# A change to a kernel

A Trainium2 kernel in raw Bass. Each change is traced through the code before it is run; then its result is given, and at the end why.

## The inputs

From the reference program:

~~~python
kernel_name = 'mk_decoder_preln_d4_seqx_r4_a9b01e'
~~~

The reference program's inputs, by name, type and shape:

~~~text
x: float32 [16, 112, 256]
ctx_768: float32 [16, 375, 192]
mask_BxS2_bf1: bool [16, 375]
L0_attn_mu_x: float32 [256]
L0_attn_W_x1: float32 [160, 256]
L0_attn_W_x2: float32 [256, 160]
L0_attn_x_bias: float32 [5, 256]
L0_attn_W_r: float32 [128, 256]
L0_attn_W_k: float32 [128, 256]
L0_attn_W_v: float32 [256, 256]
L0_attn_W_g: float32 [256, 256]
L0_attn_A_w: float32 [64, 256]
L0_attn_B_w: float32 [128, 64]
L0_attn_b_w: float32 [128]
L0_attn_bonus: float32 [4, 32]
L0_attn_gn_weight: float32 [256]
L0_attn_gn_bias: float32 [256]
L0_attn_W_o: float32 [256, 256]
L0_xattn_Wq: float32 [256, 256]
L0_xattn_bq: float32 [256]
L0_xattn_Wk: float32 [192, 256]
L0_xattn_bk: float32 [256]
L0_xattn_Wv: float32 [192, 256]
L0_xattn_bv: float32 [256]
L0_xattn_Wo: float32 [256, 256]
L0_xattn_bo: float32 [256]
L0_ffn_router_w: float32 [256, 8]
L0_ffn_w1: float32 [256, 1024]
L0_ffn_b1: float32 [1024]
L0_ffn_w2: float32 [1024, 256]
L0_ffn_b2: float32 [256]
L1_attn_pre_norm_w: float32 [256]
L1_attn_in_proj_w: float32 [768, 256]
L1_attn_short_w: float32 [768, 1, 3]
L1_attn_short_b: float32 [768]
L1_attn_log_poles: float32 [256, 16, 1]
L1_attn_residues: float32 [256, 16]
L1_attn_D_skip: float32 [256]
L1_attn_out_proj_w: float32 [256, 256]
L1_attn_post_norm_w: float32 [256]
L1_attn_l1_w: float32 [672, 256]
L1_attn_l2_w: float32 [672, 256]
L1_attn_l3_w: float32 [256, 672]
L1_xattn_Wq: float32 [256, 512]
L1_xattn_Wk: float32 [192, 512]
L1_xattn_Wv: float32 [192, 512]
L1_xattn_Wo: float32 [512, 256]
L1_xattn_bo: float32 [256]
L1_ffn_W1: float32 [8, 256, 1024]
L1_ffn_b1: float32 [8, 1024]
L1_ffn_W2: float32 [8, 512, 256]
L1_ffn_b2: float32 [8, 256]
L1_ffn_Wr: float32 [256, 8]
L1_ffn_br: float32 [8]
L2_attn_qkv_w: float32 [768, 256]
L2_attn_qkv_b: float32 [768]
L2_attn_kn_g: float32 [16]
L2_attn_kn_b: float32 [16]
L2_attn_vn_g: float32 [16]
L2_attn_vn_b: float32 [16]
L2_attn_temperature: float32 [16, 1, 1]
L2_attn_attn_bias: float32 [16, 16, 16]
L2_attn_p1_w: float32 [256, 256]
L2_attn_p1_b: float32 [256]
L2_attn_p2_w: float32 [256, 256]
L2_attn_p2_b: float32 [256]
L2_xattn_Wq: float32 [256, 256]
L2_xattn_Wk: float32 [192, 256]
L2_xattn_Wv: float32 [192, 256]
L2_xattn_Wo: float32 [256, 256]
L2_ffn_w_gate: float32 [8, 256]
L2_ffn_W1: float32 [8, 256, 1024]
L2_ffn_b1: float32 [8, 1024]
L2_ffn_W2: float32 [8, 1024, 256]
L2_ffn_b2: float32 [8, 256]
L3_attn_Wq: float32 [256, 256]
L3_attn_bq: float32 [256]
L3_attn_Wk: float32 [256, 256]
L3_attn_bk: float32 [256]
L3_attn_Wv: float32 [256, 256]
L3_attn_bv: float32 [256]
L3_attn_Wo: float32 [256, 256]
L3_attn_bo: float32 [256]
L3_attn_head_mask: float32 [16]
L3_xattn_Wq: float32 [256, 256]
L3_xattn_bq: float32 [256]
L3_xattn_Wk: float32 [256, 192]
L3_xattn_bk: float32 [256]
L3_xattn_Wv: float32 [256, 192]
L3_xattn_bv: float32 [256]
L3_ffn_w_gate: float32 [256, 16]
L3_ffn_w_noise: float32 [256, 16]
L3_ffn_W1: float32 [16, 256, 512]
L3_ffn_b1: float32 [16, 512]
L3_ffn_W2: float32 [16, 512, 256]
L3_ffn_b2: float32 [16, 256]
~~~

## The kernel

This version passes the check below. Parts that the changes do not touch are left out, as marked.

~~~python
from contextlib import ExitStack
import numpy as np
import concourse.bass as bass
from concourse import mybir
F32 = mybir.dt.float32
U8 = mybir.dt.uint8
ACT = mybir.ActivationFunctionType
ALU = mybir.AluOpType
AX = mybir.AxisListType
T, B, D = 112, 16, 256
N = T * B
S2, CD = 375, 192
# ... lines 13 to 15 left out
KP = 128
KW, KN = 125, 3
CR = CD // 2
# ... lines 19 to 24 left out
    def __init__(self, sem, base=HEAD):
        self.sem, self.base = sem, base
    def at(self, n):
        return self.sem, self.base + n
# ... lines 29 to 33 left out
    def link(self, ins):
        ins.then_inc(self.counter.sem, 1)
        self.n += 1
        self.eng.wait_ge(*self.counter.at(self.start + self.n))
# ... lines 38 to 49 left out
class Core:
    def __init__(self, nc, ctx):
        self.nc, self.signals, self.tiles = nc, {}, 0
        self.X = ctx.enter_context(nc.sbuf_tensor("X", [T, B * D], F32))
        self.XT = ctx.enter_context(nc.sbuf_tensor("XT", [KP, 2, N], F32))
        self.ident = ctx.enter_context(nc.sbuf_tensor("ident", [KP, KP], F32))
        self.ps = ctx.enter_context(nc.psum_tensor("ps", [KP, 8, 512], F32))
# ... lines 57 to 94 left out
        off, p, cols = layout[field]
# ... lines 96 to 99 left out
def layer_norm(k, pack=None, keep=None, rms_w=None, source=None, plain=True, ahead=None,
               meanwhile=None):
    nc = k.nc
    src = source if source is not None else k.X
    with ExitStack() as ctx:
# ... lines 105 to 110 left out
        half = sb("ln_half", [T, B])
# ... lines 112 to 114 left out
        HB = B // 2
# ... lines 116 to 214 left out
def feed_forward(k, name, dram, layout, experts, rows, hidden, gated, act_fn, gates=None, src=None):
    nc = k.nc
    src = k.XT if src is None else src
# ... lines 218 to 223 left out
    with ExitStack() as ctx:
# ... lines 225 to 247 left out
        with nc.Block(no_gpsimd_drain=True) as block:
# ... lines 249 to 260 left out
            def _(pe):
                for t, s, h, e, g in steps(pe):
                    turn = e // 2 if isinstance(e, int) else None
                    pe.wait_ge(*w_in[s].at(16 * (e // 2 + 1) if turn is not None else 8 * (e - s) + 16))
                    for m in range(hidden):
# ... lines 266 to 269 left out
                        for half in range(2 if gated else 1):
                            bank = 2 * (m % 2) + half if gated else m % ring
# ... lines 272 to 288 left out
            def _(act):
                for t, s, h, e, g in steps(act):
                    if gated:
                        for m in range(hidden):
                            act.wait_ge(*up.at(t * hidden + m + 1))
                            act.wait_ge(*used.at(t * hidden + m - 1))
                            act.activation(first[:, m % 2, :], k.ps[0:rows, 2 * (m % 2), 0:GT], act_fn,
                                           bias=b1[s][:, m:m + 1] if b1 else 0.0).then_inc(acted.sem, 1)
                    else:
                        act.wait_ge(*down.at(t - 1))
                        for m in range(hidden):
                            act.wait_ge(*up.at(t * hidden + m + 1))
                            act.activation(hT[:, h, m, :], k.ps[0:rows, m % ring, 0:GT], act_fn,
                                           bias=b1[s][:, m:m + 1] if b1 else 0.0).then_inc(acted.sem, 1)
# ... lines 303 to 328 left out
def router(k, E, w, bias, gates, mode):
    nc = k.nc
    with ExitStack() as ctx:
# ... lines 332 to 343 left out
        with nc.Block(no_gpsimd_drain=True) as block:
# ... lines 345 to 364 left out
            def _(act):
                k.table(act, ACT.Identity)
                with act.Fori(0, G // 2) as i:
                    for u in range(2):
                        act.wait_ge(*mm.at(2 * i + u + 1))
                        act.wait_ge(*tr.at(2 * i + u - 1))
                        act.activation(lt[:, u, :], k.ps[0:E, u, 0:GT], ACT.Identity,
                                       bias=bias if bias is not None else 0.0).then_inc(ev.sem, 1)
# ... lines 373 to 458 left out
    layer_norm(k, pack=(tile, dram, lay["_total"]))
# ... lines 460 to 462 left out
        E = lay["router"][2] // 2
# ... lines 464 to 471 left out
    E = len(logits)
# ... lines 473 to 517 left out
KT = 128
# ... lines 519 to 523 left out
        self.tiles = token_tiles(E)
# ... lines 525 to 625 left out
def expert_tiles(k, route, name, weights, layout, rows_in, rows_out, hidden, gated, act_fn):
# ... lines 627 to 629 left out
    turned = (2 if gated else 1) * hidden
    wide = turned * KP
    halves = wide // 512
    assert halves == 2 and NT % 2 == 1
    with ExitStack() as ctx:
# ... lines 635 to 651 left out
        with nc.Block(no_gpsimd_drain=True) as block:
            @block.sync
            def _(sp):
                def load(t, u):
                    sp.dma_start(xs[:, u, :], rows_in[bass.ds(t * KT, KT), :]).then_inc(x_in[u].sem, 16)
                def store(t, u):
                    sp.wait_ge(*s["rg_y"].at(t + 1))
                    sp.dma_start(rows_out[bass.ds(t * KT, KT), :], y[:, u, :]).then_inc(y_out[u].sem, 16)
# ... lines 660 to 675 left out
            def _(pe):
# ... lines 677 to 683 left out
                def first_product(t, u):
                    e = expert(mybir.EngineType.PE, t)
                    pe.wait_ge(*s["rg_xT"].at(t + 1))
                    for half in range(2):
                        pe.wait_ge(*s["rg_hs"].at(2 * t + half - 1))
# ... lines 689 to 702 left out
                def turn_hidden(t, u):
                    for half in range(2):
                        pe.wait_ge(*s["rg_hs"].at(2 * t + half + 1))
                        pe.wait_ge(*s["rg_first" if gated and half == 0 else "rg_hT"].at(t))
# ... lines 707 to 723 left out
            def _(act):
                def copy_tokens(t, u):
                    act.wait_ge(*s["rg_turned"].at(t + 1))
                    act.wait_ge(*s["rg_up"].at(2 * (t - 1)))
                    act.activation(xT[:, u, :, :], chunks(k.ps[:, 4 + u, 0:2 * KT], 2), ACT.Copy).then_inc(
                        s["rg_xT"].sem, 1)
                def step(t, u):
# ... lines 731 to 737 left out
                    for m in range(hidden):
                        if m == 4:
                            act.wait_ge(*s["rg_ut"].at(2 * t + 2))
                        last = act.activation(first[:, m, :] if gated else hT[:, u, m, :],
                                              k.ps[:, 2 + m // 4, (m % 4) * KT:(m % 4 + 1) * KT], act_fn,
                                              bias=weights[:, bass.ds(e * total + (ob + m), 1)])
# ... lines 744 to 747 left out
            def _(v):
# ... lines 749 to 752 left out
                def step(t, u):
                    v.wait_ge(*s["rg_ut"].at(2 * t))
                    for half in range(2):
                        v.wait_ge(*s["rg_up"].at(2 * t + half + 1))
                        v.tensor_copy(hs[:, half * 512:(half + 1) * 512], k.ps[:, half, 0:512]).then_inc(
# ... lines 758 to 803 left out
    E = spec["experts"]
# ... lines 805 to 816 left out
    layer_norm(k, pack=(tile, dram, lay["_total"]), keep=xn, ahead=load_experts)
# ... lines 818 to 829 left out
def context_attention(k, ctx, name, packs, H, dh, mask=False, clamp=False):
# ... lines 831 to 833 left out
    pack = {f: p(f) for f in lay if f != "_total"}
    C = H * dh // KP
    HD = H * dh
    wq, wk, wv = (chunks(pack[f], 2) for f in ("wq", "wk", "wv"))
    wo = chunks(pack["wo"], C)
    R = max(dh, 32)
    E = R // dh
    W = KP // R
    UB = H // W
    U = 2 * UB
    TURNS = B // 2
# ... lines 845 to 850 stand in the diff
    KT = sb("kT", [KP, 2, C, S2])
    V = sb("v", [KW, 2, KN, HD // R, R + (E - 1) * dh])
    qm = sb("qm", [KP, 2, E, C, T])
    bqs = sb("bqs", [KP, E * C])
    sa = sb("sa", [T, 2, W, S2]) if first_pass else None
    P = sb("p", [T, 4, W, S2])
    PT = sb("pT", [KW, 4, KN, W, T])
    oT = sb("oT", [KP, 2, C, T])
    ng, rs, ri = (sb(n, [T, 4, W]) for n in ("ng", "rs", "ri"))
    mu8 = sb("mu8", [T, B * S2], U8) if mask else None
    mb = sb("mb", [T, 2, S2]) if mask else None
    s = k.signals
# ... lines 863 to 870 stand in the diff
        if mask:
            sp.dma_start(mu8[:, :], k.aps["in_mask"].rearrange("(a b) n -> a (b n)", a=1)
                         .broadcast_to([T, B * S2])).then_inc(s["x_in"].sem, 16)
# ... lines 874 to 880 stand in the diff
            g.wait_ge(*s["pack_in"].at(32))
            for e in range(E):
                ch.link(g.tensor_tensor(bqs[:, e * C:(e + 1) * C], pack["bq"],
                                        pack["qs"][:, e:e + 1].broadcast_to([KP, C]), ALU.mult))
# ... lines 885 to 893 stand in the diff
                  (3, "c"): ("V", 2)}
    by_vector = ("K", "Q", "V", "O")
    TURN, OUT = 2, 3
# ... lines 897 to 911 stand in the diff
        if (p, at) not in places:
# ... lines 913 to 921 stand in the diff
        for n in range(U):
            step(0, n, True, False)
        with eng.Fori(1, TURNS - 1) as i:
            for n in range(U):
                step(i, n, False, False)
        for n in range(U + TAIL):
            step(TURNS - 1, n, False, True)
    def heads(m):
# ... lines 930 to 935 left out
    def turned(t):
        return k.ps[0:KW, 4 + t % 2, 0:W * T]
    with nc.Block(no_gpsimd_drain=True) as block:
        @block.sync
        def _(sp):
            for b in (2, 3):
                sp.wait_ge(*job_mm.at(prepared(b - 2, J_V)))
                load_context(sp, b, b % 2)
            with sp.Fori(2, TURNS) as i:
                for u in range(2):
                    sp.wait_ge(*job_mm.at(prepared(i * 2 + u - 2, J_V)))
                    load_context(sp, i * 2 + u, u)
        @block.gpsimd
        def _(g):
# ... lines 950 to 953 left out
            with g.Fori(0, TURNS) as i:
                for m in range(U):
                    g.wait_ge(*s["ri_done"].at(i * U + m + 1))
                    g.tensor_tensor(P[:, m % 4, :, :], P[:, m % 4, :, :],
                                    ri[:, m % 4, :].unsqueeze(2).broadcast_to([T, W, S2]),
                                    ALU.mult).then_inc(s["prob_done"].sem, 1)
# ... lines 960 to 966 stand in the diff
                        last = pe.matmul(k.ps[:, bank, 0:S2], wk[0:kr, kc, c * KP:(c + 1) * KP],
                                         src[0:kr, u, kc, :], start=(kc == 0), stop=(kc == 1))
                elif kind == "Q":
                    for c in range(C):
                        for kc in range(2):
                            last = pe.matmul(k.ps[:, bank, c * T:(c + 1) * T], wq[:, kc, c * KP:(c + 1) * KP],
                                             k.XT[:, kc, bass.ds(b * T, T)], start=(kc == 0), stop=(kc == 1))
                else:
                    for kc in range(2):
                        rows = kr + kc
                        last = pe.matmul(k.ps[0:KW, bank, 0:HD], src[0:rows, u, kc, c * KW:(c + 1) * KW],
                                         wv[0:rows, kc, :], start=(kc == 0), stop=(kc == 1))
                last.then_inc(job_mm.sem, 1)
            def job(i, n, at, first, last_turn):
                what = place(i, n, at, first, last_turn)
                if what is None:
# ... lines 983 to 988 stand in the diff
                pe.wait_ge(*s["ot_ev"].at(b - 1))
                for c in range(C):
                    last = pe.matmul(k.ps[0:T, 6, 0:D], oT[:, u, c, :], wo[:, c, :], start=(c == 0),
                                     stop=(c == C - 1))
                last.then_inc(job_mm.sem, 1)
            def turn_over(i, m, parts, first):
# ... lines 995 to 1005 left out
            def step(i, n, first, last_turn):
                if W == 2:
                    job(i, n, "a", first, last_turn)
                if n < U:
                    b, u, p = batch_of(i, n)
                    if p == 0:
                        pe.wait_ge(*job_out.at(prepared(b, J_Q)))
# ... lines 1013 to 1029 left out
                else:
                    job(i, n, "b", first, last_turn)
                    turn_over(i, n - TURN, (0, 1), first)
                    job(i, n, "c", first, last_turn)
                m = n - OUT
                if m < U and m % E == E - 1 and not (first and m < 0):
                    b, u, p = batch_of(i, m)
# ... lines 1037 to 1042 stand in the diff
                        for kc in range(KN):
                            for j in strips:
                                last = pe.matmul(k.ps[j * R:j * R + R, 7, c * T:(c + 1) * T],
                                                 V[:, u, kc, c * W + j, e * dh:e * dh + R],
                                                 PT[:, q % 4, kc, j, :], start=(kc == 0 and e == 0),
                                                 stop=(kc == KN - 1 and e == E - 1))
                    last.then_inc(s["pv_mm"].sem, 1)
                if W == 2:
                    turn_over(i, n - TURN, (2,), first)
# ... lines 1052 to 1059 stand in the diff
            def step(i, n, first, last_turn):
                b, u, p = batch_of(i, n)
                if p == OUT and not (first and n < UB):
                    act.wait_ge(*s["pv_mm"].at(b * (UB // E)))
                    act.wait_ge(*job_mm.at(job_count(b - 1, J_OUT)))
                    act.activation(oT[:, 1 - u, :, :], chunks(k.ps[:, 7, 0:C * T], C), ACT.Copy).then_inc(
                        s["ot_ev"].sem, 1)
# ... lines 1067 to 1070 left out
            def store_turned(i, m, parts, first):
                if m >= U or (first and m < 0):
                    return
                for kc in parts:
                    t = m * KN + kc
                    if kc == 0:
                        act.wait_ge(*s["pv_mm"].at(i * (U // E) + (m - 4) // E + 1))
# ... lines 1078 to 1090 left out
                                              scale=-1.0 if mask else 1.0, accum_out=rs[:, n % 4, j:j + 1])
                    if h == HALVES - 1:
                        last.then_inc(s["exp_done"].sem, 1)
            k.table(act, ACT.Exp)
            stream(act, step)
        @block.vector
        def _(v):
# ... lines 1098 to 1105 stand in the diff
                    else:
                        last = v.tensor_copy(KT[:, u, c, :], k.ps[:, bank, 0:S2])
                elif kind == "Q":
                    at = chunks(k.ps[:, bank, 0:C * T], C)
                    for e in range(E):
                        by = pack["qs"][:, e:e + 1] if E > 1 else scale
                        if "bq" in pack:
                            last = v.scalar_tensor_tensor(
                                qm[:, u, e, :, :], at, by,
                                bqs[:, e * C:(e + 1) * C].unsqueeze(2).broadcast_to([KP, C, T]), ALU.mult, ALU.add)
# ... lines 1116 to 1129 stand in the diff
                if what is None or what[0] not in by_vector:
                    return
                kind, c, b, u, count = what
# ... lines 1133 to 1138 stand in the diff
                else:
                    v.wait_ge(*s["sc_mm"].at(b * UB))
                store(kind, c, 1 - u, 6)
            def share(i, m, first):
                if m < U and not (first and m < 0):
                    v.wait_ge(*s["exp_done"].at(i * U + m + 1))
                    v.reciprocal(ri[:, m % 4, :], rs[:, m % 4, :]).then_inc(s["ri_done"].sem, 1)
            def step(i, n, first, last_turn):
# ... lines 1147 to 1176 left out
                job(i, n, "b", first, last_turn)
                job(i, n, "c", first, last_turn)
                if mask and p == UB // 2 and not (last_turn and n >= UB):
                    spread_mask(b + 1, 1 - u)
            if mask:
                v.wait_ge(*s["x_in"].at(16))
                spread_mask(0, 0)
# ... lines 1184 to 1190 stand in the diff
    units = TURNS * U
    k.advance(sc_mm=units, sc_read=units if clamp else 0, max_done=units * HALVES, exp_done=units, ri_done=units,
              prob_done=units, pt_mm=units * KN, pt_ev_a=units * KN, pv_mm=units // E, ot_ev=B, job_mm=B * JN, job_out=B * JN,
              x_in=16 if mask else 0, mask_done=B if mask else 0, ctx_in0=TURNS * 16, ctx_in1=TURNS * 16,
              pool_step=1 if "bo" in pack else 0)
def self_attention(k, ctx, name, packs):
    nc, s = k.nc, k.signals
    lay, dram = packs[name]
    tile, p = pack_tile(k, ctx, name + "_pack", lay)
    wq, wk, wv, wo = (chunks(p(n), 2) for n in ("wq", "wk", "wv", "wo"))
    sb = lambda n, sh: k.tile(ctx, name + "_" + n, sh, F32)
    UH, U, TURNS = 8, 4, B // 2
    TURN, OUT = 2, 3
    xs = sb("xs", [KP, 2, 2, T])
    KT = sb("kT", [KP, 2, 2, T])
    qm = sb("qm", [KP, 2, 2, 2, T])
    bqs = sb("bqs", [KP, 4])
    V = sb("v", [T, 2, 8, 48])
# ... lines 1209 to 1212 left out
    job_mm, job_out = s["job_mm"], s["job_out"]
    def constants(g):
        ch = Chain(g, s["pool_step"])
# ... lines 1216 to 1221 left out
    layer_norm(k, pack=(tile, dram, lay["_total"]), meanwhile=constants)
    k.advance(pool_step=3)
    QK, VJ, OJ = range(3)
    def job_count(b, j):
        if isinstance(b, int) and b < 2:
            return 2 * b + 2 + j
        if isinstance(b, int) and b >= B - 1:
            return 2 * B - 1 + b if j == OJ else 3 * B - 3
        return 3 * b + j
    def before(b):
        return 2 * B - 2 + b if isinstance(b, int) and b >= B else 3 * b - 1
    def batch_of(i, n):
        return 2 * i + n // 2, (n // 2) % 2, n % 2
# ... lines 1235 to 1245 left out
    with nc.Block(no_gpsimd_drain=True) as block:
# ... lines 1247 to 1258 left out
        def _(pe):
# ... lines 1260 to 1273 left out
            def output(b, u):
                pe.wait_ge(*s["ot_ev"].at(b + 1))
# ... lines 1276 to 1278 left out
            def step(i, n, first, last_turn):
                b, u, h = batch_of(i, n)
                if n < U:
                    if h == 0:
                        pe.wait_ge(*job_out.at(b + 1 if first and b < 2 else 3 * b - 2))
# ... lines 1284 to 1291 left out
                if h == 0 and not (last_turn and n >= 2):
                    pe.wait_ge(*job_out.at(job_count(b, QK) - 1))
                    queries_and_keys(b + 1)
                if h == 1 and n < U:
                    pe.wait_ge(*job_out.at(job_count(b, VJ) - 1))
# ... lines 1297 to 1307 left out
                if m % 2 == 1 and m < U and not (first and m < 0):
                    pe.wait_ge(*s["pt_ev_a"].at(2 * (i * U + m + 1)))
                    pe.wait_ge(*job_out.at(before(b)))
                    pe.wait_ge(*s["ot_ev"].at(b - 2))
# ... lines 1312 to 1318 left out
                    last.then_inc(s["pv_mm"].sem, 1)
                if h == 1 and not first:
                    pe.wait_ge(*job_out.at(job_count(b, OJ) - 1))
# ... lines 1322 to 1325 left out
        def _(act):
            def step(i, n, first, last_turn):
                if n < U:
                    act.wait_ge(*s["max_done"].at(i * U + n + 1))
                    act.wait_ge(*s["pt_mm"].at(2 * (i * U + n - 3)))
                    for jj in range(2):
                        for q in range(4):
                            r = 4 * jj + q
                            last = act.activation(P[:, n, r, :], scores(n)[:, jj, q, :], ACT.Exp,
                                                  bias=ng[:, n, r:r + 1], accum_out=rs[:, n, r:r + 1])
                    last.then_inc(s["exp_done"].sem, 1)
                m = n - TURN
                if m < U and not (first and m < 0):
                    act.wait_ge(*s["pv_mm"].at(i * 2 + (m - 4) // 2 + 1))
# ... lines 1340 to 1346 left out
        def _(v):
            def copy_tokens(b, u):
                v.wait_ge(*job_mm.at(job_count(b - 2, VJ) if not isinstance(b, int) or b > 1 else 0))
                v.tensor_copy(xs[:, u, :, :], k.XT[:, :, bass.ds(b * T, T)]).then_inc(s["xs_copied"].sem, 1)
            def store_queries_and_keys(b, u):
# ... lines 1352 to 1357 left out
                v.tensor_tensor(KT[:, u, :, :], at[:, 2:4, :], p("bk").unsqueeze(2).broadcast_to([KP, 2, T]),
                                ALU.add).then_inc(job_out.sem, 1)
# ... lines 1360 to 1363 left out
            def step(i, n, first, last_turn):
                b, u, h = batch_of(i, n)
                if h == 1 and not first:
                    v.wait_ge(*s["pv_mm"].at(b - 1))
                    v.tensor_tensor(oT[:, u, :, :], chunks(k.ps[:, 7, 0:2 * T], 2),
                                    p("hm").unsqueeze(2).broadcast_to([KP, 2, T]), ALU.mult).then_inc(
                                        s["ot_ev"].sem, 1)
# ... lines 1371 to 1375 left out
                if h == 0 and not (last_turn and n >= 2):
                    v.wait_ge(*job_mm.at(job_count(b, QK)))
                    store_queries_and_keys(b + 1, 1 - u)
                    copy_tokens(b + 1, 1 - u)
                if h == 1 and n < U:
                    v.wait_ge(*job_mm.at(job_count(b, VJ)))
                    v.wait_ge(*s["pv_mm"].at(b - 1))
                    v.tensor_tensor(out_columns(V[:, u, :, :]),
                                    k.ps[0:T, 6, 0:D].rearrange("p (g e d) -> p g e d", e=2, d=16),
                                    p("bv")[0:T, :].rearrange("p (g e d) -> p g e d", e=2, d=16),
                                    ALU.add).then_inc(job_out.sem, 1)
                if h == 1 and not first:
                    v.wait_ge(*job_mm.at(job_count(b, OJ)))
                    v.tensor_tensor(k.x(b - 2), k.ps[0:T, 6, 0:D], k.x(b - 2), ALU.add).then_inc(job_out.sem, 1)
# ... lines 1390 to 1397 left out
ATTENTION = {
# ... lines 1399 to 1403 left out
    return np.repeat(np.eye(KP // dh, dtype=np.float32), dh, axis=0)
def with_bias_row(w, bias):
    out = np.zeros((CR + 1, 2, w.shape[1]), np.float32)
    out[:CR] = w.reshape(2, CR, -1).transpose(1, 0, 2)
    if bias is not None:
        out[CR, 1] = bias
# ... lines 1410 to 1418 stand in the diff
    for n in ("bq", "bk"):
        if n in w:
            f[n] = columns(w[n])
    if "bo" in w:
        f["bo"] = on_rows(w["bo"])
    return {name: packed(f)}
# ... lines 1425 to 1427 left out
    f.update(bq=columns(w["bq"]), bk=columns(w["bk"]), bv=on_rows(w["bv"]), bo=on_rows(w["bo"]),
             hm=columns(np.repeat(w["head_mask"], 16)), qs=parity_scale(16))
    return {name: packed(f)}
def sub_l3_xattn(k, ctx, name, packs):
# ... lines 1432 to 1434 left out
    wq, wk, wv = (chunks(p(n), 2) for n in ("wq", "wk", "wv"))
# ... lines 1436 to 1438 left out
    src = sb("src", [CR + 1, 2, 2, S2])
    def bias_row(g):
        g.wait_ge(*s["rstd_done"].at(2))
        g.memset(src[CR:CR + 1, :, :, :], 1.0).then_inc(s["pool_step"].sem, 1)
        g.wait_ge(*s["pool_step"].at(1))
    layer_norm(k, pack=(tile, dram, lay["_total"]), meanwhile=bias_row)
    k.advance(pool_step=1)
    qT = sb("qT", [KP, 2, 2, T])
    KT = sb("kT", [KP, 2, 2, S2])
    V = sb("v", [KW, 2, KN, D])
# ... lines 1449 to 1451 left out
    ctx_in = [s["ctx_in0"], s["ctx_in1"]]
    TURNS = B // 2
    with nc.Block(no_gpsimd_drain=True) as block:
        @block.sync
        def _(sp):
            with sp.Fori(0, TURNS) as i:
                for u in range(2):
                    sp.wait_ge(*s["v_mm"].at((i * 2 + u - 1) * KN))
                    sp.dma_start(src[0:CR, u, :, :], k.aps["in_ctx"][bass.ds(i * 2 + u, 1), :, :, :]
                                 .rearrange("b p c n -> (b p) c n")).then_inc(ctx_in[u].sem, 16)
        @block.tensor
        def _(pe):
            with pe.Fori(0, TURNS) as i:
                for u in range(2):
                    b = i * 2 + u
                    pe.wait_ge(*ctx_in[u].at((i + 1) * 16))
# ... lines 1468 to 1480 left out
                    for j in range(KN):
                        pe.wait_ge(*s["v_ev"].at(b * KN + j - 1))
                        bank = 3 + (u * KN + j) % 2
# ... lines 1484 to 1497 left out
                for u in range(2):
# ... lines 1499 to 1511 left out
                    last.then_inc(s["pv_mm"].sem, 1)
        @block.scalar
        def _(act):
            k.table(act, ACT.Exp)
            with act.Fori(0, TURNS) as i:
                for u in range(2):
# ... lines 1518 to 1520 left out
                    for c in range(2):
                        last = act.activation(qT[:, u, c, :], k.ps[:, 0, c * T:(c + 1) * T], ACT.Identity,
                                              bias=p("bq")[:, c:c + 1])
                    last.then_inc(s["qm_done"].sem, 1)
                    for c in range(2):
                        act.wait_ge(*s["kt_mm"].at(b * 2 + c + 1))
                        act.activation(KT[:, u, c, :], k.ps[:, 1 + c, 0:S2], ACT.Copy).then_inc(s["kt_ev"].sem, 1)
# ... lines 1528 to 1533 left out
                for u in range(2):
                    b = i * 2 + u
                    act.wait_ge(*s["pt_mm"].at(b + 1))
                    act.wait_ge(*s["pv_mm"].at(b - 1))
                    act.activation(PT[:, u, :, :], chunks(k.ps[0:KW, 7, 0:KN * T], KN), ACT.Copy).then_inc(
                        s["pt_ev_a"].sem, 1)
        @block.vector
        def _(v):
            ch = Chain(v, s["vec_step"])
            with v.Fori(0, TURNS) as i:
                ch.turn(i, 4)
                for u in range(2):
                    b = i * 2 + u
                    v.wait_ge(*s["pv_mm"].at(b - 1))
                    for j in range(KN):
                        v.wait_ge(*s["v_mm"].at(b * KN + j + 1))
                        v.tensor_copy(V[:, u, j, :], k.ps[0:KW, 3 + (u * KN + j) % 2, 0:D]).then_inc(
# ... lines 1551 to 1557 left out
                for u in range(2):
# ... lines 1559 to 1561 left out
                    v.wait_ge(*s["pv_mm"].at(b + 1))
# ... lines 1563 to 1568 left out
def host_l3_xattn(name, a):
    w = {key[len(name) + 1:]: v for key, v in a.items() if key.startswith(name + "_")}
    return {name: packed(dict(wq=by_rows(w["Wq"].T), wk=with_bias_row(w["Wk"].T, w["bk"]),
                              wv=with_bias_row(w["Wv"].T, w["bv"]), bq=columns(w["bq"])))}
CH = 7
# ... lines 1574 to 1576 left out
SUP = SUBS * CH
NSUP = T // SUP
def project_out(k, make, wo, residual="X", out=None):
    nc = k.nc
    s = k.signals
    with ExitStack() as ctx:
# ... lines 1583 to 1591 left out
        with nc.Block(no_gpsimd_drain=True) as block:
            @block.vector
            def _(v):
# ... lines 1595 to 1599 left out
                def finish(i):
                    for u in range(2):
# ... lines 1602 to 1606 left out
                        else:
                            v.tensor_tensor(out[:, bass.ds(b * D, D)], k.ps[0:T, 2 + u, 0:D],
                                            residual[:, bass.ds(b * D, D)], ALU.add).then_inc(s["res_done"].sem, 1)
# ... lines 1610 to 1642 left out
def sub_l0_attn(k, ctx, name, packs):
# ... lines 1644 to 1646 left out
    layer_norm(k, pack=(tile, dram, lay["_total"]))
    s = k.signals
    outer = lambda n, sh: k.tile(ctx, name + "_" + n, sh, F32)
    V = outer("V", [T, B * D])
    GV = outer("G", [T, B * D])
    R, K, E = (outer(n, [KP, N]) for n in ("R", "K", "E"))
    with ExitStack() as mid:
# ... lines 1654 to 1661 left out
        wr, wk, wa, wv, wg = (chunks(p(n), 2) for n in ("wr", "wk", "wa", "wv", "wg"))
# ... lines 1663 to 1683 left out
        def bank(n):
            return 4 + n % 4
        with nc.Block(no_gpsimd_drain=True) as block:
# ... lines 1687 to 1729 left out
            def _(pe):
# ... lines 1731 to 1745 left out
                def wide(n, w, g, j, rows=KP):
# ... lines 1747 to 1814 left out
            def _(act):
                k.table(act, ACT.Tanh)
                def store(n, dst, rows, cols, fn, **kw):
                    act.wait_ge(*prod.at(n + 1))
                    act.activation(dst, k.ps[rows, bank(n), 0:cols], fn, **kw).then_inc(done.sem, 1)
# ... lines 1820 to 1840 left out
    O = V
    rwkv_matrix(k, name, p, R, K, E, V, O)
    with ExitStack() as mid:
        sb = lambda n, sh: k.tile(mid, name + "_" + n, sh, F32)
        BH, HV = B * 4, D // 4
        gw, sq = sb("gw", [T, B * D]), sb("sq", [T, B * D])
        mean, var, rstd, half = (sb(n, [T, BH]) for n in ("mean", "var", "rstd", "half"))
        heads = lambda t: t[:, :].rearrange("p (h v) -> p h v", v=HV)
        batches = lambda t: t[:, :].rearrange("p (b d) -> p b d", b=B)
        wide = lambda t: t[:, :].unsqueeze(2).broadcast_to([T, BH, HV])
# ... lines 1851 to 1882 left out
def rwkv_matrix(k, name, p, R, K, E, V, O):
    nc, s = k.nc, k.signals
    with ExitStack() as ctx:
# ... lines 1886 to 1921 left out
        with nc.Block(no_gpsimd_drain=True) as block:
# ... lines 1923 to 1967 left out
            def _(v):
# ... lines 1969 to 1979 left out
                def factors(g):
# ... lines 1981 to 1999 left out
                    for m in range(SUBS - 1):
                        cols = slice(m * CH, (m + 1) * CH)
# ... lines 2002 to 2085 left out
                def store(g, b):
                    n = g * GB + b
                    act.wait_ge(*outs.at(n + 1))
                    act.activation(O[:, n * D:(n + 1) * D], k.ps[0:T, 6 + b % 2, 0:D], ACT.Copy).then_inc(copied.sem, 1)
# ... lines 2090 to 2105 left out
            def _(pe):
# ... lines 2107 to 2122 left out
                def scores(g, b):
# ... lines 2124 to 2130 left out
                    for m in range(1, SUBS):
                        cols = slice(m * CH, (m + 1) * CH)
                        pe.matmul(near_out[:, :, cols], KB2[:, u, m - 1, b * T:(b + 1) * T], near_q[:, :, cols],
                                  start=True, stop=True)
                    for i in range(1, NSUP):
                        cols = slice(i * SUP, (i + 1) * SUP)
# ... lines 2137 to 2179 left out
    for rows in (64, 96):
# ... lines 2181 to 2198 left out
def project_features(k, w, C, dst, bias=None, fn=ACT.Identity, meanwhile=None):
    s = k.signals
    with k.nc.Block(no_gpsimd_drain=True) as block:
# ... lines 2202 to 2215 left out
        def _(act):
            k.table(act, fn)
            with act.Fori(0, G) as g:
                for c in range(C):
                    act.wait_ge(*s["lin_mm"].at(g * C + c + 1))
                    act.activation(dst[:, c, bass.ds(g * GT, GT)], k.ps[:, c, 0:GT], fn,
                                   bias=bias[:, c:c + 1] if bias is not None else 0.0).then_inc(
# ... lines 2223 to 2226 left out
    return bass.AP(tensor=ap.tensor, offset=ap.offset + (n - 1) * step, ap=[*ap.ap[:-1], [-step, n]])
TQ = 64
NQ = D // TQ
def sub_l1_attn(k, ctx, name, packs):
# ... lines 2231 to 2234 left out
    U = outer("u", [T, B * D])
    layer_norm(k, pack=(tile, dram, lay["_total"]), keep=U, rms_w=p("pre_w"))
    YR = outer("yr", [T, B * D])
    rows_dram = nc.dram_tensor(name + "_h", [2 * T - 1, D], F32).ap()
    with ExitStack() as mid:
# ... lines 2240 to 2248 left out
        with ExitStack() as inner:
# ... lines 2250 to 2258 left out
            prod, based, conv, ready, turned, moved = (s[n] for n in ("p_a", "p_b", "p_c", "p_d", "p_e", "p_f"))
            with nc.Block(no_gpsimd_drain=True) as block:
# ... lines 2261 to 2269 left out
                def _(pe):
                    def project(g):
                        for m in range(6):
                            pe.wait_ge(*conv.at(g * 6 + m - 5))
                            for kc in range(2):
                                last = pe.matmul(k.ps[:, m, 0:GT], w[:, kc, m * KP:(m + 1) * KP],
                                                 k.XT[:, kc, bass.ds(g * GT, GT)], start=(kc == 0),
                                                 stop=(kc == 1))
                            last.then_inc(prod.sem, 1)
# ... lines 2279 to 2368 left out
        with ExitStack() as inner:
# ... lines 2370 to 2372 left out
            cut, prod, out, turned, done = (s[n] for n in ("p_a", "p_b", "p_c", "p_d", "p_e"))
# ... lines 2374 to 2456 left out
def sub_l2_attn(k, ctx, name, packs):
# ... lines 2458 to 2461 left out
    U = sb("u", [T, B * D])
    layer_norm(k, pack=(tile, dram, lay["_total"]), keep=U)
# ... lines 2464 to 2475 left out
    heads = lambda t: t.rearrange("p (h d) -> p h d", d=hd)
    def centre_weights(v):
        ch = Chain(v, s["vec_step"])
# ... lines 2479 to 2491 left out
    with nc.Block(no_gpsimd_drain=True) as block:
# ... lines 2493 to 2546 left out
        def _(v):
# ... lines 2548 to 2566 left out
            def mix(b):
# ... lines 2568 to 2571 left out
                v.tensor_tensor(km[:, b % 2, :, :], km[:, b % 2, :, :], chunks(p("bias"), 2), ALU.add).then_inc(
# ... lines 2573 to 2583 left out
def on_diagonal(blocks, rows=16):
    out = np.zeros((KP, 2, KP), np.float32)
    for h in range(16):
        c, at = h // 8, (h % 8) * rows
# ... lines 2588 to 2599 left out
def build_program(nc, aps, layouts, layers):
    with ExitStack() as ctx:
        k = Core(nc, ctx)
        packs = {name: (lay, aps["in_" + name]) for name, lay in layouts.items()}
        k.aps = aps
# ... lines 2605 to 2624 left out
        tiles = token_tiles(8) + 2
# ... lines 2626 to 2628 left out
        with nc.Block(no_gpsimd_drain=True) as block:
# ... lines 2630 to 2634 left out
            def _(act):
                act.wait_ge(*k["vec_step"].at(1))
                act.dma_start(k.rows_in.rearrange("(n p) d -> p n d", p=KT),
                              routed_zeros[:, :].unsqueeze(1).broadcast_to([KT, tiles, D])).then_inc(
                                  k["rows_zeroed"].sem, 16)
            @block.sync
            def _(sp):
                sp.dma_start(k.X[:, :].rearrange("t (b d) -> t b d", b=B),
                             aps["in_x"].rearrange("b t d -> t b d")).then_inc(k["x_in"].sem, 16)
# ... lines 2644 to 2669 left out
def by_rows(w, rows=KP):
    return w.reshape(-1, rows, w.shape[1]).transpose(1, 0, 2).reshape(rows, -1)
def columns(v, rows=KP):
    return v.reshape(-1, rows).T
def on_rows(v, parts=KP):
    return np.broadcast_to(v.reshape(1, -1), (parts, v.size))
# ... lines 2676 to 2710 left out
def kernel(**inputs):
# ... lines 2712 to 2717 left out
        arrays.update(host_context(inputs))
    nc = bacc.Bacc("TRN2", target_bir_lowering=False, num_devices=1)
    aps = {n: nc.dram_tensor(n, v.shape, mybir.dt.from_np(v.dtype), kind="ExternalInput").ap()
           for n, v in arrays.items()}
    aps["out"] = nc.dram_tensor("out", (B, T, D), F32, kind="ExternalOutput").ap()
    build_program(nc, aps, {n: v[1] for n, v in laid.items()}, LAYERS)
# ... lines 2724 to 2732 stand in the diff
          "L3_attn", "L3_xattn", "L3_ffn"]
~~~

## The check

Each version is built for the chip and then run in the instruction-level simulator with its race detector on. The run must end, and the outputs must be finite and agree with the reference within bounds. A version can fail by a data race, a semaphore race, a deadlock, NaN or inf, wrong values, a read of memory that it has not written, or a refusal by the build. The simulator fills memory that was never written with NaN and refuses most reads of bytes that still belong to an earlier tile.

## Change 1, to the kernel above

~~~diff
--- before.py
+++ after.py
@@ -845,6 +845,7 @@
     HALVES = W // 2
     kr = CR
     scale = float(dh) ** -0.5
+    paired = W == 4
     first_pass = mask or clamp
     sb = lambda n, sh, d=F32: k.tile(ctx, name + "_" + n, sh, d)
     src = sb("src", [KP, 2, 2, S2])
@@ -863,8 +864,9 @@
     ctx_in = [s["ctx_in0"], s["ctx_in1"]]
     job_mm, job_out = s["job_mm"], s["job_out"]
     def load_context(sp, b, u):
-        sp.dma_start(src[0:CR, u, :, :], k.aps["in_ctx"][bass.ds(b, 1), :, :, :]
-                     .rearrange("b p c n -> (b p) c n")).then_inc(ctx_in[u].sem, 16)
+        to, name = (src[:, u, :, :], "in_ctx_128") if paired else (src[0:CR, u, :, :], "in_ctx")
+        sp.dma_start(to, k.aps[name][bass.ds(b, 1), :, :, :].rearrange("b p c n -> (b p) c n")).then_inc(
+            ctx_in[u].sem, 16)
     def first_loads(sp):
         for u in range(2):
             load_context(sp, u, u)
@@ -874,7 +876,8 @@
     def constants(g):
         ch = Chain(g, s["pool_step"])
         g.wait_ge(*s["rstd_done"].at(2))
-        ch.link(g.memset(src[CR:CR + 1, :, :, :], 1.0))
+        if not paired:
+            ch.link(g.memset(src[CR:CR + 1, :, :, :], 1.0))
         if E > 1:
             ch.link(g.memset(V[:, :, :, :, :], 0.0))
         if "bq" in pack:
@@ -885,9 +888,8 @@
         constants.links = ch.n
     layer_norm(k, pack=(tile, dram, lay["_total"]), ahead=first_loads, meanwhile=constants)
     k.advance(pool_step=constants.links)
-    if W == 4:
-        places = {(0, "a"): ("K", 0), (0, "b"): ("K", 1), (1, "a"): ("O", 0), (1, "b"): ("Q", 0),
-                  (2, "b"): ("V", 0), (3, "a"): ("V", 1), (3, "b"): ("V", 2)}
+    if paired:
+        places = {(0, "a"): ("K", 0), (0, "b"): ("V", 2), (1, "a"): ("O", 0), (1, "b"): ("Q", 0), (3, "b"): ("V", 0)}
     else:
         places = {(0, "a"): ("K", 0), (0, "b"): ("K", 1), (1, "a"): ("K", 2), (1, "b"): ("K", 3),
                   (2, "a"): ("O", 0), (2, "b"): ("Q", 0), (3, "a"): ("V", 0), (3, "b"): ("V", 1),
@@ -897,15 +899,27 @@
     order = list(places.values())
     JN, J_OUT = len(order), order.index(("O", 0))
     TAIL = UB + list(places)[J_OUT][0] + 1
-    first_jobs = [what for what in order if what[0] != "O"]
     J_Q, J_V = order.index(("Q", 0)), order.index(("V", KN - 1))
+    own = (J_OUT, J_V) if paired else (J_OUT,)
+    first_jobs = [what for j, what in enumerate(order) if j not in own]
+    first_banks = (0, 2, 3) if paired else [j % 6 for j in range(len(first_jobs))]
     def job_count(b, j):
+        if paired:
+            if isinstance(b, int) and b < 2:
+                return (JN - 1) * b + JN - 1 + j - (1 if j > J_OUT else 0)
+            if isinstance(b, int) and b > B - 2:
+                return JN * B - JN + 1 + j if b == B - 1 else JN * B - 1 + b - B
+            return b * JN + JN - 3 + j
         if isinstance(b, int) and b < 2:
             return (b + 1) * (JN - 1) + j + (1 if j < J_OUT else 0)
         if isinstance(b, int) and b > B - 2:
             return B * JN - B - 1 + b
         return b * JN + JN - 2 + j
     def prepared(b, j):
+        if j in own:
+            return job_count(b, j)
+        if paired and isinstance(b, int) and b == 0:
+            return len(first_jobs)
         return JN - 1 if isinstance(b, int) and b == 0 else job_count(b - 1, j)
     def place(i, n, at, first, last_turn):
         b, u, p = batch_of(i, n)
@@ -913,9 +927,10 @@
             return None
         kind, c = places[p, at]
         opening, closing = first, last_turn and n >= UB
-        if (kind == "O" and opening) or (kind != "O" and closing):
+        j = order.index((kind, c))
+        if (kind == "O" and opening) or (kind != "O" and closing and not (j in own and n < U)):
             return None
-        return kind, c, b, u, job_count(b, order.index((kind, c)))
+        return kind, c, b, u, job_count(b, j)
     def batch_of(i, n):
         return 2 * i + n // UB, (n // UB) % 2, n % UB
     def stream(eng, step):
@@ -960,7 +975,26 @@
         @block.tensor
         def _(pe):
             def project(kind, c, b, u, bank):
-                if kind == "K":
+                if kind == "K" and paired:
+                    pe.wait_ge(*ctx_in[u].at(8 * (b - u) + 16))
+                    for c in range(C):
+                        pe.matmul(k.ps[:, bank + c, 0:S2], wk[:, 0, c * KP:(c + 1) * KP], src[:, u, 0, :], start=True,
+                                  stop=False)
+                    for c in range(C):
+                        rows = slice(64 * c, 64 * c + 64)
+                        last = pe.matmul(k.ps[:, bank + c, 0:S2], wk[rows, 1, c * KP:(c + 1) * KP], src[rows, u, 1, :],
+                                         start=False, stop=True)
+                elif kind == "V" and paired:
+                    tiles = [(t, slice(0, HD), slice(0, HD)) for t in range(2)] if c == 0 else [
+                        (2, slice(HD, HD + KP), slice(t * KP, (t + 1) * KP)) for t in range(2)]
+                    for half, (t, to, cols) in enumerate(tiles):
+                        pe.matmul(k.ps[0:KW, bank + half, to], src[:, u, 0, t * KW:(t + 1) * KW], wv[:, 0, cols],
+                                  start=True, stop=False)
+                    for half, (t, to, cols) in enumerate(tiles):
+                        rows = slice(64 * half, 64 * half + 64)
+                        last = pe.matmul(k.ps[0:KW, bank + half, to], src[rows, u, 1, t * KW:(t + 1) * KW],
+                                         wv[rows, 1, cols], start=False, stop=True)
+                elif kind == "K":
                     if c == 0:
                         pe.wait_ge(*ctx_in[u].at(8 * (b - u) + 16))
                     for kc in range(2):
@@ -983,6 +1017,11 @@
                     return
                 kind, c, b, u, count = what
                 pe.wait_ge(*job_out.at(count - 1))
+                if paired and (kind, c) == order[J_V]:
+                    project(kind, c, b, u, 6)
+                    return
+                if paired and kind == "V":
+                    pe.wait_ge(*s["ot_ev"].at(b))
                 if kind != "O":
                     project(kind, c, b + 1, 1 - u, 6)
                     return
@@ -1037,6 +1076,8 @@
                     pe.wait_ge(*s["pt_ev_a"].at((i * U + m + 1) * KN))
                     if p == E - 1:
                         pe.wait_ge(*job_out.at(prepared(b, J_V)))
+                        if paired and not (last_turn and n >= U):
+                            pe.wait_ge(*job_out.at(job_count(batch_of(i, n)[0], J_V)))
                         pe.wait_ge(*s["ot_ev"].at(b))
                     for q in range(p - E + 1, p + 1):
                         c, e, strips = heads(q)
@@ -1052,8 +1093,8 @@
             for j, (kind, c) in enumerate(first_jobs):
                 if j >= 6:
                     pe.wait_ge(*job_out.at(6))
-                project(kind, c, 0, 0, j % 6)
-            pe.wait_ge(*job_out.at(JN - 1))
+                project(kind, c, 0, 0, first_banks[j])
+            pe.wait_ge(*job_out.at(len(first_jobs)))
             stream(pe, step)
         @block.scalar
         def _(act):
@@ -1098,8 +1139,29 @@
             def spread_mask(b, u):
                 v.tensor_scalar(mb[:, u, :], mu8[:, bass.ds(b * S2, S2)], -1.0, FMAX, ALU.add,
                                 ALU.mult).then_inc(s["mask_done"].sem, 1)
+            def store_values(t, u, at, heads):
+                out = V[:, u, t, heads, :].rearrange("p g (x d) -> p g x d", d=dh)[:, :, 0:3:2, :]
+                at = at.rearrange("p (g e d) -> p g e d", e=E, d=dh)
+                if "bv" not in pack:
+                    return v.tensor_copy(out, at)
+                bias = pack["bv"][0:KW, heads.start * R:heads.stop * R].rearrange("p (g e d) -> p g e d", e=E, d=dh)
+                return v.tensor_tensor(out, at, bias, ALU.add)
             def store(kind, c, u, bank):
-                if kind == "K":
+                if kind == "K" and paired:
+                    for c in range(C):
+                        if "bk" in pack:
+                            last = v.tensor_scalar(KT[:, u, c, :], k.ps[:, bank + c, 0:S2], pack["bk"][:, c:c + 1],
+                                                   None, ALU.add)
+                        else:
+                            last = v.tensor_copy(KT[:, u, c, :], k.ps[:, bank + c, 0:S2])
+                elif kind == "V" and paired:
+                    for half in range(2):
+                        if c == 0:
+                            last = store_values(half, u, k.ps[0:KW, bank + half, 0:HD], slice(0, HD // R))
+                        else:
+                            last = store_values(2, u, k.ps[0:KW, bank + half, HD:HD + KP],
+                                                slice(half * KP // R, (half + 1) * KP // R))
+                elif kind == "K":
                     if "bk" in pack:
                         last = v.tensor_scalar(KT[:, u, c, :], k.ps[:, bank, 0:S2], pack["bk"][:, c:c + 1], None,
                                                ALU.add)
@@ -1116,14 +1178,7 @@
                         else:
                             last = v.tensor_scalar(qm[:, u, e, :, :], at, by, None, ALU.mult)
                 else:
-                    at = k.ps[0:KW, bank, 0:HD]
-                    if E == 1:
-                        out = V[:, u, c, :, :]
-                        at = at.rearrange("p (h d) -> p h d", d=dh)
-                    else:
-                        out = V[:, u, c, :, :].rearrange("p g (x d) -> p g x d", d=dh)[:, :, 0:3:2, :]
-                        at = at.rearrange("p (g e d) -> p g e d", e=E, d=dh)
-                    last = v.tensor_copy(out, at)
+                    last = v.tensor_copy(V[:, u, c, :, :], k.ps[0:KW, bank, 0:HD].rearrange("p (h d) -> p h d", d=dh))
                 last.then_inc(job_out.sem, 1)
             def job(i, n, at, first, last_turn):
                 what = place(i, n, at, first, last_turn)
@@ -1133,6 +1188,10 @@
                 v.wait_ge(*job_mm.at(count))
                 if kind == "O":
                     v.tensor_tensor(k.x(b - 2), k.ps[0:T, 6, 0:D], k.x(b - 2), ALU.add).then_inc(job_out.sem, 1)
+                    return
+                if paired and (kind, c) == order[J_V]:
+                    v.wait_ge(*s["pv_mm"].at((b - 1) * (UB // E)))
+                    store(kind, c, u, 6)
                     return
                 if kind == "V":
                     v.wait_ge(*s["pv_mm"].at(b * (UB // E)))
@@ -1184,7 +1243,7 @@
             for j, (kind, c) in enumerate(first_jobs):
                 if kind in by_vector:
                     v.wait_ge(*job_mm.at(j + 1))
-                    store(kind, c, 0, j % 6)
+                    store(kind, c, 0, first_banks[j])
             if "bo" in pack:
                 v.wait_ge(*s["pool_step"].at(1))
             stream(v, step)
@@ -1410,9 +1469,17 @@
     return out.reshape(CR + 1, -1)
 def parity_scale(dh):
     return head_rows(dh).reshape(KP, -1, 32 // dh).sum(axis=1) * np.float32(dh) ** -0.5
+def rest_twice(rows):
+    return np.stack([rows[0:KP], np.concatenate([rows[KP:], rows[KP:]])], axis=1)
 def host_attention(name, a):
     w = {key[len(name) + 1:]: v for key, v in a.items() if key.startswith(name + "_")}
-    f = dict(wq=by_rows(w["Wq"]), wo=by_rows(w["Wo"]), wk=by_rows(w["Wk"], CR), wv=with_bias_row(w["Wv"], w.get("bv")))
+    f = dict(wq=by_rows(w["Wq"]), wo=by_rows(w["Wo"]))
+    if ATTENTION[name]["dh"] < 32:
+        f.update(wk=rest_twice(w["Wk"]).reshape(KP, -1), wv=rest_twice(w["Wv"]).reshape(KP, -1))
+        if "bv" in w:
+            f["bv"] = on_rows(w["bv"])
+    else:
+        f.update(wk=by_rows(w["Wk"], CR), wv=with_bias_row(w["Wv"], w.get("bv")))
     dh = ATTENTION[name]["dh"]
     if dh < 32:
         f.update(qs=parity_scale(dh))
@@ -2724,9 +2791,11 @@
     r = run_bass_kernel_spmd(nc, [arrays], core_ids=[0])
     return r.results[0]["out"]
 def host_context(inputs):
-    c = np.asarray(inputs["ctx_768"]).transpose(0, 2, 1).reshape(B, 2, CR, S2).transpose(0, 2, 1, 3)
+    turned = np.asarray(inputs["ctx_768"]).transpose(0, 2, 1)
+    c = turned.reshape(B, 2, CR, S2).transpose(0, 2, 1, 3)
     m = np.asarray(inputs["mask_BxS2_bf1"]).view(np.uint8)
-    return {"in_ctx": np.ascontiguousarray(c), "in_mask": np.ascontiguousarray(m)}
+    wide = np.stack([rest_twice(t) for t in turned])
+    return {"in_ctx": np.ascontiguousarray(c), "in_ctx_128": np.ascontiguousarray(wide), "in_mask": np.ascontiguousarray(m)}
 SUB = {"L3_attn": self_attention, "L3_xattn": sub_l3_xattn, "L0_attn": sub_l0_attn, "L1_attn": sub_l1_attn, "L2_attn": sub_l2_attn}
 HOST = {"L3_attn": host_l3_attn, "L3_xattn": host_l3_xattn, "L0_attn": host_l0_attn, "L1_attn": host_l1_attn, "L2_attn": host_l2_attn}
 LAYERS = ["L0_attn", "L0_xattn", "L0_ffn", "L1_attn", "L1_xattn", "L1_ffn", "L2_attn", "L2_xattn", "L2_ffn",
~~~

### Trace

1. Hunks in order.
 - `paired = W == 4`.
 - `load_context`: paired layers load all 128 partitions of `src` from `in_ctx_128`.
 - `constants`: the ones row is dropped when paired.
 - `places`: five jobs, K0, V2, O, Q, V0. V2 now belongs to its own batch.
 - `own`, `first_jobs`, `first_banks`, `job_count`, `prepared`, `place`: new counts for `job_mm` and `job_out`.
 - PE `project`: K and V pairs go to `bank` and `bank + 1`. PE `job` adds an `ot_ev` wait, and the pv step adds a `job_out` wait.
 - Vector: `store_values`, a paired `store`, and a `pv_mm` wait for V2.
 - Host: `rest_twice`, a `bv` field, `in_ctx_128`.

2. Shapes. W=4 gives R=32. With dh=16: E=2 and V's last dimension is 32+16=48. UB=4 from the positions p=0..3. C=2 fits `bank + c` and HD=256. The host uses `dh < 32` where the kernel uses `W == 4`; these differ only for dh=32. The `ATTENTION` table is left out, so no claim rests on dh=32.

3. Layout. `rest_twice` on 192 rows stacks rows 0..127 with rows 128..191 repeated twice, giving (128, 2, n). `chunks(pack["wk"], 2)` then has chunk 0 as rows 0..127, and chunk 1 holds the rest on partitions 0-63 and again on 64-127. `src` follows the same layout. For c=0 rows 0..63 and for c=1 rows 64..127 are contracted, the same rows in both operands, so each output sums 128+64=192 products once. `in_ctx_128` is (B,128,2,S2), and its view (128,2,375) matches `src[:, u, :, :]`. All 128 partitions are written before K, which waits on `ctx_in`. The ones row is no longer read, and the bias comes from `bv` in `store_values`. That is legal: one PSUM input, one SBUF input, all starting at partition 0.

4. PSUM groups. Per pair the order is full to bank, full to bank+1, rows 0-63 to bank, rows 64-127 to bank+1. Do different row tiles share a bank, which the Trainium skill's PSUM page warns against? The two 64-row matmuls target different banks. The full matmul uses all row groups, overlapping its follower, and matmuls complete in program order by the TensorE page. Each bank has one `start=True` followed by one accumulate, so no other start clears its bits in between. V2 uses columns 256..384, inside 512.

5. Count of jobs. `order` is K0=0, V2=1, O=2, Q=3, V0=4; JN=5, J_OUT=2, J_V=1, J_Q=3. First jobs K, Q, V0 take counts 1..3.
 - b=0 has no O: K 4, V2 5, Q 6, V0 7. `job_count(0, j)` gives 4, 5, 4+3-1=6, 7.
 - b=1: 8, 9, 10, 11.
 - b=2: 5*2+2+j = 12..16. The general form runs to b=14: 72..76.
 - b=15 closing: V2 passes because `n < U`, giving 76+1=77; O is 78.
 - b=16: O = 80-1+0=79. b=17: 80. TAIL is 4+1+1=6, so n reaches 13, which is b=17, p=1. The `advance` of B*JN=80 agrees.

6. Symbolic batches at the seam. At i=1, n=0, m=-3, pv has b=1 symbolically, so `prepared(b, J_V)` gives 5+2+1=8, while V2 of batch 1 is 9. Is pv then too early? The next line waits `job_count(batch_of(i, n)[0], J_V)`, with b=2: 13. That covers 9. `prepared(b, J_Q)` at b=2 gives 5+2+3=10, the true Q count. ACT's `job_count(b - 1, J_OUT)` at b=2 gives 9, which is met before that point; oT slot 1 has no earlier reader then.

7. Reload of `src`. The last reader of batch b's slot is now V2 at b, p=0. Loads of 2 and 3 wait `prepared(0, J_V)=5` and `prepared(1, J_V)=9`; in the loop the first is b=2: 13. Each is exactly V2 of that batch. K for b+2 comes one batch later, so the load is not circular.

8. Bank 7, the riskiest part. pv of batch b-1 writes it at b, p=0 and p=2; ACT reads it at b, p=3, raising `ot_ev` to b. The V0 job at b, p=3 waits `ot_ev.at(b)`, so ACT's read is over. K at b+1, p=0 follows V0 on the same queue and waits `job_out` for V0's store. V2 waits K's store. Then pv at p=0: is it ahead of the vector's read of V2 in bank 7? The added wait on V2's count (13 at b=2, 73 at b=14, 77 at b=15) closes that. At n>=U no pair writes remain, and the guard skips the wait. Q and O stay within bank 6. The second pv at p=2 meets no pair job.

9. V slots. V0 at b stores into 1-u after `pv_mm` b*2, which is all of batch b-1. V2 at b stores into u after (b-1)*2, all of batch b-2, the last user of that slot. The value at b=0 is -2, within what `HEAD` already serves elsewhere (`2 * (i * U + n - 3)` reaches -6). KT slot 1-u is still guarded by `sc_mm` at b*UB; both chunks are stored in one job after it.

10. First jobs. Banks are K 0,1; Q 2; V0 3,4. The stream waits `job_out` 3. V was zeroed inside `layer_norm`'s `constants`, before this block. The vector's in-order store gives counts 1..3.

11. Deadlock. PE's pv at step n waits V2, which the vector stores in job "b" near the end of its step n. Can the vector need that pv first? V2 needs `pv_mm` only through batch b-2. Its earlier waits in step n lie in lines 1147-1176, left out. The W=4 branch of PE's step is also left out, though the printed `else` branch runs job "b" and the turns of parts (0, 1) ahead of pv. V0's `ot_ev` wait at p=3 needs ACT's opening of step p=3, which needs pv from PE step p=2 and O at b-1, p=1; both are earlier on PE. No printed line closes a cycle.

12. Space. `wk` and `wv` keep their 2*HD columns; `bv` adds HD floats, 1 KiB per partition. The total cannot be formed.

13. Weighing. The riskiest new access is the pair jobs' use of bank 7 beside pv and ACT's read. It is closed by `pe.wait_ge(*s["ot_ev"].at(b))` on one side and the added V2 wait before pv on the other. Counts agree from first job to 80. What remains open is the left-out order within steps. The forecast is a pass.

Verdict before the run: it passes the check (chance of passing: 80 in 100).

### Result

The version passed the check. It also gave the right result on a Trainium2 chip.

## Why change 1 passed

A near version deadlocked:

~~~text
DeadlockException: Deadlock detected!
simulate(): machine quiescent with 35 timeline(s) still parked — deadlock:
  core 0 I-2280: parked on SemWait { wait: SyncWait { sync_type: semaphore, id: 177, ant_name: Some("job_mm"), wait_mode: sem_ge_imm, wait_value: Some(73), wait_reg: None }, receive_overhead_ns: 0 }
  core 0 I-2345: parked on SemWait { wait: SyncWait { sync_type: semaphore, id: 179, ant_name: Some("ri_done"), wait_mode: sem_ge_reg, wait_value: None, wait_reg: Some("Pool_tmp_2342") }, receive_overhead_ns: 35 }
[cut]
~~~

From that version to this one:

~~~diff
--- before.py
+++ after.py
@@ -1018,9 +1018,9 @@
                 kind, c, b, u, count = what
                 pe.wait_ge(*job_out.at(count - 1))
-                if paired and kind == "V":
-                    pe.wait_ge(*s["ot_ev"].at(b))
                 if paired and (kind, c) == order[J_V]:
                     project(kind, c, b, u, 6)
                     return
+                if paired and kind == "V":
+                    pe.wait_ge(*s["ot_ev"].at(b))
                 if kind != "O":
                     project(kind, c, b + 1, 1 - u, 6)
~~~

The easiest place to break is the order of the two tests in the PE `job`. V2 runs at position 0 of batch b, V0 at position 3. `ot_ev` reaches b only when ACT, at position 3, has read bank 7 after `act.wait_ge(*s["pv_mm"].at(b * (UB // E)))`. The last pv for that count is issued by PE at position 2.

Here V2 takes `project(kind, c, b, u, 6)` and returns before `pe.wait_ge(*s["ot_ev"].at(b))`; only V0 waits, after that pv. V2 needs no such wait: the V0 job one batch earlier waited for `ot_ev` at b-1, and no pv has written bank 7 since.

In the near version the wait stood first, so V2 waited too. For batch 0 it asks for 0. For batch 1 it asks for 1, which needs a pv behind it on the same in-order PE stream: a cycle. The message shows a wait on `job_mm` at 73 and Pool on `ri_done`. `at` adds a base, so 73 likely stands for count 9, V2 of batch 1, if the unprinted `HEAD` is 64. The message does not name the PE wait. The deciding rule comes from the code: a wait may not need work queued behind it on its own engine.

The trace in hindsight. Steps 8 and 11 decided it: V0's `ot_ev` wait at position 3 needs pv from position 2 and O at b-1, position 1, both already issued. The trace named that wait's place correctly but did not say why V2 must be exempt from it; K follows V0 on PE, and V2 follows K, which gives the cover. Recounted, the job counts 4 to 7, 8 to 11, 12 to 16, 72 to 76, then 77 to 80 stand, as do the reload waits 5, 9 and 13. 

Step 2 takes dh=16 and UB=4 without the `ATTENTION` lines. Step 11 left open the orders inside left-out lines; the pass in the simulator settles them for a deadlock there, and the correct chip run agrees. Step 12's space doubt is settled by the build.

To carry over. When jobs of one kind move to different positions in a software pipeline, check each job's wait separately: the work that raises the semaphore must not be queued behind that wait on the same engine.
